# A change to a kernel

A Trainium2 kernel in raw Bass. Each change is traced through the code before it is run; then its result is given, and at the end why.

## The inputs

The reference program's inputs, by name, type and shape:

~~~text
x: float32 [32, 32, 128]
ctx_1024: float32 [32, 257, 128]
mask_1x1xSxS2_ik1: int32 [1, 1, 32, 257]
L0_xattn_Wq: float32 [128, 128]
L0_xattn_Wk: float32 [128, 128]
L0_xattn_Wv: float32 [128, 128]
L0_xattn_Wo: float32 [128, 128]
L0_xattn_bo: float32 [128]
L0_attn_q1_w: float32 [128, 128]
L0_attn_q1_b: float32 [128]
L0_attn_k1_w: float32 [128, 128]
L0_attn_k1_b: float32 [128]
L0_attn_k2_w: float32 [128, 128]
L0_attn_k2_b: float32 [128]
L0_attn_gw_w: float32 [8, 1]
L0_attn_gw_b: float32 [1]
L0_attn_sw_w: float32 [8, 1]
L0_attn_sw_b: float32 [1]
L0_attn_cp_w: float32 [128, 128]
L0_attn_cp_b: float32 [128]
L0_ffn_router_w: float32 [16, 128]
L0_ffn_bias: float32 [16]
L0_ffn_gate_w: float32 [16, 128, 128]
L0_ffn_up_w: float32 [16, 128, 128]
L0_ffn_down_w: float32 [16, 128, 128]
L0_ffn_sh_gate_w: float32 [128, 256]
L0_ffn_sh_up_w: float32 [128, 256]
L0_ffn_sh_down_w: float32 [256, 128]
L1_xattn_wq: float32 [128, 128]
L1_xattn_bq: float32 [128]
L1_xattn_wk: float32 [128, 128]
L1_xattn_bk: float32 [128]
L1_xattn_wv: float32 [128, 128]
L1_xattn_bv: float32 [128]
L1_xattn_wo: float32 [128, 128]
L1_xattn_bo: float32 [128]
L1_xattn_wnq: float32 [8, 8]
L1_xattn_bnq: float32 [8]
L1_xattn_wnk: float32 [8, 8]
L1_xattn_bnk: float32 [8]
L1_xattn_temperature: float32 [16, 1, 1]
L1_xattn_gamma: float32 [128]
L1_attn_w_qkv: float32 [384, 128]
L1_attn_w_proj: float32 [128, 128]
L1_attn_b_proj: float32 [128]
L1_attn_w_dwc: float32 [128, 3]
L1_attn_b_dwc: float32 [128]
L1_ffn_Wq: float32 [128, 128]
L1_ffn_routers: float32 [255, 128]
L1_ffn_leaf_keys: float32 [256, 128]
L1_ffn_leaf_values: float32 [256, 128]
L1_ffn_Wout_w: float32 [128, 128]
L1_ffn_Wout_b: float32 [128]
L2_attn_Wq: float32 [128, 128]
L2_attn_Wk: float32 [128, 128]
L2_attn_Wv: float32 [128, 128]
L2_attn_Wo: float32 [128, 128]
L2_attn_lambda_q1: float32 [8]
L2_attn_lambda_k1: float32 [8]
L2_attn_lambda_q2: float32 [8]
L2_attn_lambda_k2: float32 [8]
L2_ffn_Wg: float32 [128, 16]
L2_ffn_w1: float32 [16, 128, 512]
L2_ffn_w2: float32 [16, 512, 128]
L3_xattn_Wq: float32 [128, 128]
L3_xattn_b_q: float32 [128]
L3_xattn_Wk: float32 [128, 128]
L3_xattn_b_k: float32 [128]
L3_xattn_Wv: float32 [128, 128]
L3_xattn_b_v: float32 [128]
L3_xattn_Wo: float32 [128, 128]
L3_xattn_b_o: float32 [128]
L3_attn_Wk: float32 [128, 128]
L3_attn_Wq: float32 [128, 128]
L3_attn_Wv: float32 [128, 128]
L3_attn_Wo: float32 [128, 128]
L3_attn_bo: float32 [128]
L3_attn_kln_w: float32 [8]
L3_attn_kln_b: float32 [8]
L3_attn_qln_w: float32 [8]
L3_attn_qln_b: float32 [8]
L3_ffn_gate_w: float32 [128, 8]
L3_ffn_gate_b: float32 [8]
L3_ffn_w1: float32 [8, 128, 512]
L3_ffn_b1: float32 [8, 512]
L3_ffn_w2: float32 [8, 512, 128]
L3_ffn_b2: float32 [8, 128]
L3_ffn_ws1: float32 [128, 512]
L3_ffn_bs1: float32 [512]
L3_ffn_ws2: float32 [512, 128]
L3_ffn_bs2: float32 [128]
~~~

## The kernel

This version passes the check below. Parts that the changes do not touch are left out, as marked.

~~~python
from contextlib import ExitStack
import numpy as np
import concourse.bass as bass
from concourse import mybir
F32 = mybir.dt.float32
BF16 = mybir.dt.bfloat16
I32 = mybir.dt.int32
ALU = mybir.AluOpType
ACT = mybir.ActivationFunctionType
AX = mybir.AxisListType
P = 128
B, Q = 32, 32
T = B * Q
KEYS = 257
NT = T // P
HB = 512
HALVES = (0, 1)
# ... lines 18 to 57 left out
def constant_blocks():
# ... lines 59 to 67 left out
    blocks = {
# ... lines 69 to 86 left out
        "key_back": np.broadcast_to(np.arange(KEYS)[None, :] - 512.0, (P, KEYS)),
        "slot_iota": np.broadcast_to(np.arange(T)[None, :], (P, T)),
        "slot_of": p + P * np.arange(NT)[None, :],
        "until": p <= c,
        "before16": np.broadcast_to((np.arange(16)[None, :] < np.arange(16)[:, None]).reshape(1, 256), (P, 256)),
        "rest16": np.broadcast_to(15.0 - np.arange(16)[None, :], (P, 16)),
# ... lines 93 to 97 left out
        "expert_back": np.broadcast_to(np.arange(16)[None, :] - 64.0, (P, 16)),
    }
    return {k: np.ascontiguousarray(v, dtype=np.float32) for k, v in blocks.items()}
def part_selectors(n):
    r = np.arange(3 * n)[None, :, None] % n == np.arange(n)[:, None, None]
    return np.ascontiguousarray(np.broadcast_to(r, (n, 3 * n, P))).astype(mybir.dt.np(BF16))
# ... lines 104 to 110 left out
FAMILIES = {
# ... lines 112 to 124 left out
    "block_y": [(n + "_y", 4) for n in ("l0x", "l2a", "l3a")],
    "block_s_read": [(n + "_s_read", 4) for n in ("l0x", "l2a", "l3a")],
# ... lines 127 to 133 stand in the diff
    "operands_prepared": [("l0a_gb", 1), ("l2a_ls", 1)],
    "queries_ready": [("l0a_qp", 2), ("l1a_qf", 2), ("l2a_qrope", 2), ("l3a_qn", 2)],
# ... lines 136 to 138 left out
    "units_weighted": [("l0f_mix", 32), ("l3f_mix", 64)],
# ... lines 140 to 150 left out
    "summed": [("l1x_var", 2), ("l2a_var", 2)],
    "turned": [("l0a_tr", 4), ("l1f_t", 4), ("l2f_xt", 1)],
# ... lines 153 to 161 stand in the diff
    "counts_ready": [("l1a_num", 2), ("l2f_pre", 1)],
    "gates_multiplied": [("l1f_g", 4), ("l2f_row", 2)],
# ... lines 164 to 167 left out
    "second_masked": [("l0b_masked", 8), ("l2x_hit", 8)],
    "second_kept": [("l0b_pt", 4), ("l2x_sim", 8)],
# ... lines 170 to 179 stand in the diff
        ("ls", 2), ("el", 2), ("tl", 2), ("att", 5))},
}
# ... lines 182 to 187 left out
def build(nc, io):
    ctx = ExitStack()
    with ctx:
        def sb(name, shape, dt=F32):
            return ctx.enter_context(nc.sbuf_tensor(name, shape, dt))
        sems = {}
        def sem(name):
            name = FAMILY.get(name, (name, 0))[0]
            if name not in sems:
                sems[name] = ctx.enter_context(nc.semaphore(name))
            return sems[name]
        def since(name, n):
            return n + FAMILY.get(name, (name, 0))[1]
        ps = ctx.enter_context(nc.psum_tensor("ps", [P, 8, HB], F32))
# ... lines 202 to 204 left out
        X = sb("X", [P, T])
        XN = sb("XN", [P, T])
        SCRATCH = sb("SCRATCH", [P, 6, T])
        A0, A1, A2, A3, A4, A5 = (SCRATCH[:, i, :] for i in range(6))
        TOK = sb("TOK", [P, NT, P])
        CT32 = sb("CT32", [P, B, Q])
# ... lines 211 to 221 left out
        DIFF = sb("DIFF", [P, 2, 16, Q])
        ST = sb("ST", [P, 4, 64])
        def cst(name):
            a, n = CONST_COLS[name]
            return CST[:, a:a + n]
# ... lines 227 to 230 left out
        def half(x, h):
            return x[:, h * HB:(h + 1) * HB]
        def tile4(x, t):
            return x[:, t * P:(t + 1) * P].rearrange("p (b q) -> p b q", b=4)
        def over(x, axis, n):
            y = x.unsqueeze(axis)
            shape = list(y.shape)
            shape[axis] = n
            return y.broadcast_to(shape)
# ... lines 240 to 250 left out
        PX = sb("PX", [P, 2, 4, KEYS])
        CONVW = sb("CONVW", [P, 3])
        ROUT = sb("ROUT", [P, 255])
        WG2 = sb("WG2", [P, 16])
# ... lines 255 to 261 stand in the diff
            return m
        def inverse_tensor(pe, name, n, sq, mat, banks, between=None):
# ... lines 264 to 275 left out
            for h in HALVES:
                pe.wait_ge(sem(name + "_inv"), since(name + "_inv", 2 * n + h + 1))
                for t in range(4):
                    root = ROOT[:, h, t:t + 1].broadcast_to([P, P]) if k == 1 else half(sq, h)[:, t * P:(t + 1) * P]
                    m = pe.transpose(ps[:, banks[1] + h, t * P:(t + 1) * P], root, cst("ident"))
                m.then_inc(sem(name + "_spread"), 1)
        def inverse_scalar(act, name, n, mat, bank, eps):
            for h in HALVES:
                act.wait_ge(sem(name + "_var"), since(name + "_var", 2 * n + h + 1))
                w4 = 4 * P // GROUPS[mat]
                act.activation(ROOT[:, h, 0:w4], ps[:, bank + h, 0:w4], ACT.Sqrt, bias=eps).then_inc(sem(name + "_sd"), 1)
# ... lines 287 to 302 left out
        def norm_scalar(act, name, n, xc, sq, mat, eps, bank=0, between=None):
# ... lines 304 to 310 left out
            inverse_scalar(act, name, n, mat, bank + 2, eps)
            if between:
                between(1)
        def norm_vector(dve, name, n, src, xc, sq, mat, out, out_ready, bank=0, between=None):
            for h in HALVES:
                dve.wait_ge(sem(name + "_mean"), since(name + "_mean", 2 * n + h + 1))
                dve.tensor_tensor(half(xc, h), half(src, h), ps[:, bank + h, :], ALU.subtract).then_inc(sem(name + "_xc"), 1)
# ... lines 318 to 322 left out
            for h in HALVES:
                dve.wait_ge(sem(name + "_spread"), since(name + "_spread", 2 * n + h + 1))
                dve.tensor_tensor(half(out, h), half(xc, h), ps[:, bank + h, :], ALU.mult).then_inc(sem(out_ready), 1)
# ... lines 326 to 331 left out
        def project(pe, weight, src, banks, done, waits=()):
            for h in HALVES:
                for name, count in waits:
                    pe.wait_ge(sem(name), since(name, count + h))
                pe.matmul(ps[:, banks[h], :], weight, half(src, h), start=True, stop=True).then_inc(sem(done), 1)
# ... lines 337 to 395 left out
        def block_softmax_vector(dve, name, out):
            for u in range(PAIRS + 2):
                if u < PAIRS:
# ... lines 399 to 408 left out
                    dve.tensor_tensor(sm3, s3, over(mx3, 3, Q), ALU.subtract).then_inc(sem(name + "_s_read"), 1)
                if 1 <= u <= PAIRS:
# ... lines 411 to 413 left out
                    total, inv = ST[:, 1, 0:32], ST[:, 2, 0:32]
# ... lines 415 to 457 left out
        def heads_products(pe, masked, other, u, after=None):
# ... lines 459 to 462 left out
            for b in range(8):
                n = 8 * u + b
                for g in range(4):
                    m = pe.matmul(ps[:, g, b * Q:(b + 1) * Q], masked[32 * g:32 * g + 32, n, :],
                                  other[32 * g:32 * g + 32, n * Q:(n + 1) * Q], start=(after is None), stop=True,
                                  skip_group_check=True)
# ... lines 469 to 505 left out
        def heads_vector(dve, name, out):
            for u in range(PAIRS + 2):
                if u < PAIRS:
# ... lines 509 to 514 left out
                    dve.tensor_tensor(sm, s4, over(mx, 3, Q), ALU.subtract).then_inc(sem(name + "_s_read"), 1)
# ... lines 516 to 554 left out
        def l0x_scalar(act):
# ... lines 556 to 559 left out
            for h in HALVES:
                act.wait_ge(sem("l0x_k"), since("l0x_k", h + 1))
                act.copy(half(A3, h), ps[:, 6 + h, :]).then_inc(sem("l0x_kc"), 1)
# ... lines 563 to 568 left out
        def l0x_vector(dve):
# ... lines 570 to 573 left out
            dve.wait_ge(sem("ld_small"), since("ld_small", 16 * SMALL_LOADS))
# ... lines 575 to 600 left out
        RT = sb("RT", [P, 12, P])
        def half_tok(x, h):
            return x[:, 4 * h:4 * h + 4, :].rearrange("p t c -> p (t c)")
        def l0a_tensor(pe):
            def vtile(u):
                if u >= 2:
                    pe.wait_ge(sem("l0a_vs"), since("l0a_vs", u - 1))
                heads_values_tensor(pe, 4 + u % 2, XN, cst("ident"), u).then_inc(sem("l0a_hv"), 1)
# ... lines 609 to 627 left out
            pe.matmul(ps[:, 6, P:2 * P], cst("until_row"), RT[:, 0, :], start=True, stop=True).then_inc(sem("l0a_c"), 1)
# ... lines 629 to 639 left out
            for u in range(PAIRS + 2):
# ... lines 641 to 658 left out
                if 1 <= u <= PAIRS:
# ... lines 660 to 663 left out
                    heads_values_tensor(pe, 6 + n % 2, A1, cst("ident"), n).then_inc(sem("l0b_hv"), 1)
# ... lines 665 to 676 left out
        def l0a_scalar(act):
# ... lines 678 to 683 left out
            act.activation(RT[:, 0, :], ps[:, 6, 0:P], ACT.Sigmoid, bias=vec("L0_attn_gw_b")).then_inc(sem("l0a_gs"), 1)
# ... lines 685 to 688 left out
            act.activation(RT[:, 1, :], ps[:, 7, 0:P], ACT.Sigmoid, bias=vec("L0_attn_sw_b")).then_inc(sem("l0a_rs"), 1)
            act.wait_ge(sem("l0a_gmax"), since("l0a_gmax", 1))
            act.activation(RT[:, 0, :], RT[:, 0, :], ACT.Ln).then_inc(sem("l0a_ln"), 1)
            vtile(0)
            act.wait_ge(sem("l0a_cum"), since("l0a_cum", 1))
            act.activation(RT[:, 2, :], RT[:, 2, :], ACT.Exp).then_inc(sem("l0a_gc"), 1)
# ... lines 695 to 701 left out
        def l0a_vector(dve):
# ... lines 703 to 711 left out
            dve.tensor_scalar(RT[:, 0, :], RT[:, 0, :], 1e-6, None, ALU.max).then_inc(sem("l0a_gmax"), 1)
# ... lines 713 to 720 left out
            dve.tensor_scalar(RT[:, 2, :], ps[:, 6, P:2 * P], -30.0, 30.0, ALU.max, ALU.min).then_inc(sem("l0a_cum"), 1)
# ... lines 722 to 730 left out
            for h in HALVES:
                c = slice(64 * h, 64 * h + 64)
                dve.tensor_tensor(wide(half(A2, h)), over(RT[:, 4, c], 2, HD), over(RT[:, 1, c], 2, HD),
                                  ALU.mult).then_inc(sem("l0a_wide"), 1)
                dve.tensor_copy(wide(half_tok(TOK, h)), over(RT[:, 3, c], 2, HD)).then_inc(sem("l0a_wide"), 1)
# ... lines 736 to 755 left out
            for u in range(PAIRS + 2):
                if u < PAIRS:
                    keep(PTH[:, u % 2], "l0a", u)
                if 1 <= u <= PAIRS:
# ... lines 760 to 764 left out
                    dve.tensor_tensor(batches(A1[:, c])[:, :, 0:Q - 1], batches(XN[:, c])[:, :, 1:Q],
                                      batches(A2[:, c])[:, :, 0:Q - 1], ALU.subtract).then_inc(sem("l0a_et"), 1)
# ... lines 767 to 780 left out
            spread(pool, "l0b", A5, "l0a_k2s", 0, MASKEDB)
            spread(pool, "l0a", A3, "l0a_kp")
# ... lines 783 to 794 stand in the diff
            before = cst("before16").rearrange("p (j i) -> p j i", i=16)[:, 0:n, 0:n]
            dve.tensor_tensor(m, over(values, 2, n), over(values, 3, n), ALU.is_ge)
# ... lines 797 to 799 left out
            rows, cols = RT[:, 10, 0:NT * n].rearrange("p (t j) -> p t j", t=NT), RT[:, 11, 0:NT * n].rearrange("p (t j) -> p t j", t=NT)
            dve.tensor_reduce(rows, m, AX.X, ALU.add)
            dve.tensor_reduce(cols, m.rearrange("p t j i -> p t i j"), AX.X, ALU.add)
            dve.drain()
            dve.tensor_tensor(rows, rows, cols, ALU.subtract)
# ... lines 805 to 822 stand in the diff
        def route_tensor(pe, weight, n, bank=0, tiles=range(NT)):
# ... lines 824 to 840 stand in the diff
            def gate(e, h):
# ... lines 842 to 849 left out
            def gate_up(e):
                if e in (2, 10):
                    pe.wait_ge(sem("l0f_w%d" % (1 + e // 10)), since("l0f_w%d" % (1 + e // 10), 16))
# ... lines 853 to 864 stand in the diff
                        pe.wait_ge(sem("l0f_unit"), since("l0f_unit", 2 * e + h + 1))
                    else:
                        pe.wait_ge(sem("l0f_mix"), since("l0f_mix", 2 * e - 3 + h))
                    pe.matmul(ps[:, 6 + h, :], EW[:, e, 2, :], half(UNIT[:, e % UNITS], h), start=(e == 0), stop=(e == E0 - 1),
                              skip_group_check=True).then_inc(sem("l0f_down"), 1)
# ... lines 870 to 876 left out
            for e in range(2, LEAD + 1):
# ... lines 878 to 893 stand in the diff
            act.wait_ge(sem("l0f_logits"), since("l0f_logits", 2))
# ... lines 895 to 901 stand in the diff
                        act.wait_ge(sem("l0f_unit"), since("l0f_unit", 2 * e - 3 + h))
                    act.activation(half(SILU[:, e % 2], h), ps[:, h, :], ACT.Silu).then_inc(sem("l0f_silu"), 1)
                for h in HALVES:
                    act.wait_ge(sem("l0f_up"), since("l0f_up", 2 * e + h + 1))
                    act.copy(half(UP[:, e % 2], h), ps[:, 2 + h, :]).then_inc(sem("l0f_upc"), 1)
        def l0f_vector(dve):
            ln_vector(dve, 2)
            dve.tensor_copy(IDB[:], cst("ident"))
            dve.wait_ge(sem("l0f_scores"), since("l0f_scores", 1))
            scores, s = tiles(0), tiles(1)
            dve.tensor_tensor(s, scores, over(ROW[:, 0:16], 1, NT), ALU.add)
            dve.drain()
            four = RT[:, 1, :].rearrange("p (g a b) -> p g a b", a=2, b=2)
            hi, lo = (RT[:, k, 0:64].rearrange("p (g a) -> p g a", a=2) for k in (2, 3))
# ... lines 916 to 918 left out
            top, low, second = RT[:, 4, 0:32], RT[:, 5, 0:32], RT[:, 6, 0:32]
# ... lines 920 to 928 left out
            grank = tiles(7, 4)
            rank(dve, tiles(4, 4), grank, 4, big[:, 0:P])
            dve.tensor_scalar(grank, grank, 2.0, None, ALU.is_lt)
            dve.drain()
            s4 = RT[:, 1, :].rearrange("p (g e) -> p g e", e=4)
            masked = RT[:, 8, :].rearrange("p (g e) -> p g e", e=4)
            gate4 = over(RT[:, 7, 0:32], 2, 4)
            dve.tensor_tensor(masked, s4, gate4, ALU.mult)
            dve.drain()
            dve.tensor_scalar(RT[:, 7, 0:32], RT[:, 7, 0:32], 1.0, None, ALU.subtract)
# ... lines 939 to 941 left out
            chosen = tiles(9)
            rank(dve, tiles(8), chosen, 16, big)
            dve.tensor_scalar(chosen, chosen, 4.0, None, ALU.is_lt)
            dve.drain()
            dve.tensor_tensor(chosen, chosen, scores, ALU.mult)
            dve.drain()
            total = RT[:, 2, 0:NT]
            dve.tensor_reduce(total, chosen, AX.X, ALU.add)
            dve.drain()
            dve.tensor_scalar(total, total, 1e-20, None, ALU.add)
            dve.drain()
            dve.reciprocal(total, total)
# ... lines 954 to 964 stand in the diff
            for r in range(2):
                rows = slice(64 * r, 64 * r + 32)
                dve.tensor_copy(QUADS[rows], over(MBIAS[rows, 0:2 * P].rearrange("p (c k) -> p c k", c=2), 2, 4))
                dve.tensor_copy(MAXR[rows].rearrange("p k (h q) -> p k h q", h=8), over(over(cst("q_of")[rows], 1, 8), 1, 2))
            dve.tensor_tensor(ROWS[:], over(cst("eight_row"), 2, P), over(cst("head_row"), 1, 8), ALU.mult)
            for e in range(2, E0):
# ... lines 971 to 978 stand in the diff
        def l0f_gpsimd(pool):
            for e in range(E0):
# ... lines 981 to 987 left out
        def l0f_sync(sp):
            def experts(k, a, b):
                sp.dma_start(EW[:, a:b].rearrange("p e a n -> p e (a n)"),
                             io["l0f_w"][a:b].rearrange("e p c -> p e c")).then_inc(sem("l0f_w%d" % k), 16)
# ... lines 992 to 1000 stand in the diff
        VALL = part_of_turns(0, "p (b c) -> p b c", b=B, c=2 * P)
# ... lines 1002 to 1004 left out
        OUTS = PX[:].rearrange("p r g k -> p (r g k)")[:, 0:2 * HB].rearrange("p (r c) -> p r c", r=2)
        SUMS = PX[:].rearrange("p r g k -> p (r g k)")[:, 2 * HB:3 * HB].rearrange("p (r c) -> p r c", r=2)
        QUADS = sb("QUADS", [P, 2, 4, P], BF16)
        ROWS = sb("ROWS", [P, 8, P], BF16)
        MAXP = sb("MAXP", [P, 2, P], BF16)
        MAXR = sb("MAXR", [P, 2, 2 * P], BF16)
        NEGP = sb("NEGP", [P, 3, P], BF16)
        LEFTQ = sb("LEFTQ", [P, 16])
# ... lines 1013 to 1015 left out
        def ctx_loads(sp, n):
            for d in range(B // 2):
# ... lines 1018 to 1023 stand in the diff
        def kv_tensor(pe, n, wk, wv, b):
            r, p = b % 8, b % 2
            if p == 0:
                pe.wait_ge(sem(n + "_c%d" % (r // 2)), since(n + "_c%d" % (r // 2), 16 * (b // 8) + 16))
# ... lines 1028 to 1069 left out
        def parts_gpsimd(pool, n, k):
# ... lines 1071 to 1074 left out
            left = LEFTQ[:].rearrange("p (b r s) -> p b r s", b=4, r=2)
            rows = MAXP[:, k % 2, :].rearrange("p (r z) -> p r z", r=2)[:, :, 32:56]
# ... lines 1077 to 1085 left out
            pool.tensor_copy(parts[:, 2], left).then_inc(sem(n + "_pt"), 1)
            pool.drain()
        def turn_tensor(pe, n, k):
            pe.wait_ge(sem(n + "_pt"), since(n + "_pt", k + 1))
            pe.wait_ge(sem(n + "_mx"), since(n + "_mx", min(4 * k + 5, B)))
            pe.matmul(ps[:, 0, 3 * P:4 * P], MAXP[:, k % 2, :], IDB[:], start=True, stop=True).then_inc(sem(n + "_tu"), 1)
        def turn_vector(dve, n, k):
            dve.wait_ge(sem(n + "_tu"), since(n + "_tu", k + 1))
            for r in range(2):
                rows = slice(64 * r + 32, 64 * r + 64)
# ... lines 1096 to 1098 left out
        def turned_tensor(pe, n, masked, b):
# ... lines 1100 to 1108 left out
            if masked:
                for c in range(2):
                    for r in range(2):
                        rows = slice(64 * r, 64 * r + 64)
                        m = pe.matmul(ps[:, 4 + r, c * 2 * P:(c + 1) * 2 * P], QUADS[rows, c, b % 4, :], MAXR[rows, b // 4 % 2, :],
                                      start=False, stop=True, skip_group_check=True)
            else:
                for r in range(2):
                    rows = slice(64 * r + 32, 64 * r + 64)
# ... lines 1118 to 1125 left out
        def values_tensor(pe, n, b):
            m, s = b // 2, b % 2 * P
            bank = 6 + m % 2
# ... lines 1129 to 1163 left out
        def product_gpsimd(pool, n):
            pool.wait_ge(sem(n + "_kev"), since(n + "_kev", B))
            pool.tensor_tensor(A0.rearrange("p (b q) -> p b q", q=Q), A1.rearrange("p (b q) -> p b q", q=Q),
                               KALL[:, :, KEYS - 1:KEYS].broadcast_to([P, B, Q]), ALU.mult).then_inc(sem(n + "_pr"), 1)
# ... lines 1168 to 1278 left out
                    last_tensor(pe, "l1x", w("L1_xattn_wv"), w("L1_xattn_wo"), "L1_xattn_bv")
                for b in range(*SEGMENTS[segment]):
                    kv_tensor(pe, "l1x", WNK[:], w("L1_xattn_wv"), b)
            ln_tensor(pe, 3, kv)
            project(pe, WNQ[:], XN, (2, 3), "l1x_qa", [("xn_ready", 7)])
            ctx_tensor(pe, "l1x", WNK[:], w("L1_xattn_wv"), True)
# ... lines 1285 to 1287 left out
            inverse_tensor(pe, "l1x", 0, A1, "mean", (2, 4))
# ... lines 1289 to 1336 left out
        CUBE = part_of_shared(2048, "p (x t c) -> p x t c", x=2, t=NT, c=P)
# ... lines 1338 to 1342 left out
        def l1a_tensor(pe):
# ... lines 1344 to 1389 left out
            for h in HALVES:
# ... lines 1391 to 1395 left out
                pe.matmul(out[:, :, 0:Q - 1], WCONV[:, 2, :], y[:, :, 1:Q], start=False, stop=True,
                          skip_group_check=True).then_inc(sem("l1a_out"), 1)
        def l1a_scalar(act):
# ... lines 1399 to 1402 left out
            for h in HALVES:
                squares(0, h, 2 * h + 1)
                act.wait_ge(sem("l1a_r"), since("l1a_r", 2 * h + 2))
                act.copy(VTOK[:, 4 * h:4 * h + 4, :], ps[:, 4 - 4 * h:8 - 4 * h, 2 * P:3 * P]).then_inc(sem("l1a_vc"), 1)
# ... lines 1407 to 1414 left out
            for h in HALVES:
                act.wait_ge(sem("l1a_qs"), since("l1a_qs", h + 1))
                act.copy(half(A0, h), ps[:, 2 + h, :]).then_inc(sem("l1a_q2"), 1)
                act.wait_ge(sem("l1a_num"), since("l1a_num", h + 1))
                act.copy(half(A2, h), ps[:, 4 + h, :]).then_inc(sem("l1a_y"), 1)
        def l1a_vector(dve):
# ... lines 1421 to 1436 left out
            for h in HALVES:
                cube, total = half_tok(CUBE[:, 0], h), RT[:, 0, 64 * h:64 * h + 64]
# ... lines 1439 to 1445 left out
                dve.tensor_tensor(heads(half_tok(POS[:, 0], h)), heads(cube), over(total, 2, HD), ALU.mult).then_inc(sem("l1a_kf"), 1)
# ... lines 1447 to 1451 left out
            for h in HALVES:
                cube, mixed = half_tok(CUBE[:, 1], h), half_tok(POS[:, 1], h)
                own, total = (RT[:, 1 + k, 64 * h:64 * h + 64] for k in range(2))
# ... lines 1455 to 1471 left out
                dve.tensor_tensor(heads(cube), heads(cube), over(total, 2, HD), ALU.mult).then_inc(sem("l1a_qf"), 1)
# ... lines 1473 to 1500 left out
        def roots_scalar(act, t, bank):
            act.wait_ge(sem("l2x_np"), since("l2x_np", t + 1))
            act.activation(RNB[:, t, :], ps[:, bank, 0:KEYS], ACT.Sqrt).then_inc(sem("l2x_nr"), 1)
# ... lines 1504 to 1532 left out
        def l1f_scalar(act):
# ... lines 1534 to 1551 left out
            for h in HALVES:
                act.wait_ge(sem("l1f_r"), since("l1f_r", h + 1))
                act.copy(half(A1, h), ps[:, h, :]).then_inc(sem("l1f_rc"), 1)
# ... lines 1555 to 1573 left out
        def l2x_sync(sp):
            sp.wait_ge(sem("x_ready"), since("x_ready", 10))
            for t in range(NT):
                if t >= 4:
                    sp.wait_ge(sem("l2x_pv"), since("l2x_pv", t - 3))
                sp.dma_start(CX[:, t % 4], io["ctx"][:, 4 * t:4 * t + 4, :]).then_inc(sem("l2x_c%d" % (t % 4)), 16)
                sp.dma_start(CTOK[:, t % 4], io["ctx_tok"][:, 4 * t:4 * t + 4]).then_inc(sem("l2x_c%d" % (t % 4)), 16)
                if t == 3:
                    for b in range(4):
                        sp.dma_start(LASTB[32 * b:32 * b + 32].rearrange("p t n -> p (t n)"),
                                     io["ctx_last"][b:b + 1, :].broadcast_to([32, T])).then_inc(sem("l2x_last"), 16)
        def l2x_tensor(pe):
            ln_tensor(pe, 6)
            pe.wait_ge(sem("xn_ready"), since("xn_ready", 14))
            for t in range(NT + 2):
# ... lines 1589 to 1615 left out
                if t >= 2:
# ... lines 1617 to 1620 left out
                    pe.transpose(ps[:, 7, 0:P], FOUND[:, p, :], cst("ident")).then_inc(sem("l2x_tr"), 1)
        def l2x_scalar(act):
# ... lines 1623 to 1625 left out
            for t in range(NT + 1):
                if t >= 1:
# ... lines 1628 to 1631 left out
                    act.copy(HITT[:, p].rearrange("p c n -> p (c n)"), ps[:, 4 + p, 0:2 * P]).then_inc(sem("l2x_hc"), 1)
# ... lines 1633 to 1700 left out
        def l2a_scalar(act):
# ... lines 1702 to 1704 left out
            for h in HALVES:
                act.wait_ge(sem("l2a_q"), since("l2a_q", h + 1))
                act.copy(half(A0, h), ps[:, 4 + h, :]).then_inc(sem("l2a_qc"), 1)
            for h in HALVES:
                act.wait_ge(sem("l2a_k"), since("l2a_k", h + 1))
                act.copy(half(A1, h), ps[:, 6 + h, :]).then_inc(sem("l2a_kc"), 1)
            for h in HALVES:
                act.wait_ge(sem("l2a_v"), since("l2a_v", h + 1))
                act.copy(half_tok(TOK, h), ps[:, h, :]).then_inc(sem("l2a_vc"), 1)
# ... lines 1714 to 1719 left out
        def l2a_vector(dve):
# ... lines 1721 to 1730 left out
            def rotate(x, bank, k, out, done, scale):
                for h in HALVES:
                    dve.wait_ge(sem(done[0]), since(done[0], h + 1))
# ... lines 1734 to 1743 left out
                    dve.drain().then_inc(sem(done[1]), 1)
# ... lines 1745 to 1851 left out
        def l2f_scalar(act):
            ln_scalar(act, 8)
            act.wait_ge(sem("l2f_lg"), since("l2f_lg", 1))
            act.activation(RT[:, 1, :], RT[:, 0, :], ACT.Exp).then_inc(sem("l2f_e"), 1)
            act.wait_ge(sem("l2f_xt"), since("l2f_xt", 1))
            act.copy(XPARTS[:, 0], ps[:, 4:6, :].rearrange("p h (t c) -> p (h t) c", t=4)).then_inc(sem("l2f_xp"), 1)
            for r in range(1, 3):
                act.wait_ge(sem("l2f_xl"), since("l2f_xl", r))
                act.copy(XPARTS[:, r], as_tiles((A5, A3)[r - 1])).then_inc(sem("l2f_xp"), 1)
# ... lines 1861 to 1865 left out
            for h in HALVES:
                act.wait_ge(sem("l2f_ds"), since("l2f_ds", h + 1))
                act.copy(half(A0, h), ps[:, 6 + h, :]).then_inc(sem("l2f_dc"), 1)
# ... lines 1869 to 1875 left out
        def l2f_vector(dve):
# ... lines 1877 to 1880 left out
            mx, total, idx, loc, far, base = (RT[:, 4, 16 * k:16 * k + NT] for k in range(6))
# ... lines 1882 to 1888 left out
            dve.tensor_tensor(logit, lg, over(mx, 2, 16), ALU.subtract).then_inc(sem("l2f_lg"), 1)
# ... lines 1890 to 1897 left out
            dve.tensor_tensor(as_tiles(A5), ps[:, 4:6, :].rearrange("p h (t c) -> p (h t) c", t=4), XPARTS[:, 0],
                              ALU.subtract).then_inc(sem("l2f_xl"), 1)
# ... lines 1900 to 1913 left out
            for t in range(NT):
                dve.tensor_scalar(DISPATCH[:, t, :], cst("slot_iota"), slot[:, t:t + 1], None,
                                  ALU.is_equal).then_inc(sem("l2f_disp"), 1)
                if t == 3:
                    dve.wait_ge(sem("l2f_xp"), since("l2f_xp", 2))
                    dve.tensor_tensor(as_tiles(A3), as_tiles(A5), XPARTS[:, 1], ALU.subtract).then_inc(sem("l2f_xl"), 1)
# ... lines 1920 to 1922 left out
            for j in range(DUOS):
                left, y = A4[:, 0:P], ps[:, 4 + j % 2, 0:P]
# ... lines 1925 to 1941 left out
        def l2f_sync(sp):
            def load(j, at, name):
                q = j % 4
                sp.dma_start(W8[:, 2 * q:2 * q + 2, at:at + 512],
                             io["l2f_w"][2 * j:2 * j + 2, :, at:at + 512].rearrange("e p c -> p e c")).then_inc(sem("l2f_%s%d" % (name, q)), 16)
# ... lines 1947 to 2006 left out
        def l3a_scalar(act):
# ... lines 2008 to 2011 left out
            for h in HALVES:
                act.wait_ge(sem("l3a_q"), since("l3a_q", h + 1))
                act.copy(half(A3, h), ps[:, 4 + h, :]).then_inc(sem("l3a_qc"), 1)
            for h in HALVES:
                act.wait_ge(sem("l3a_k"), since("l3a_k", h + 1))
                act.copy(half(A4, h), ps[:, 6 + h, :]).then_inc(sem("l3a_kc"), 1)
# ... lines 2018 to 2037 left out
        E3 = 9
# ... lines 2039 to 2052 stand in the diff
                if n >= 2:
                    pe.wait_ge(sem("l3f_gelu"), since("l3f_gelu", 2 * n - 3 + h))
                pe.matmul(ps[:, 2 * (n % 2) + h, :], w3(n // 4)[:, n % 4 * P:(n % 4 + 1) * P], half(XN, h),
                          start=True, stop=True).then_inc(sem("l3f_h"), 1)
            def hidden_both(n):
                if n == 4:
                    pe.wait_ge(sem("l3f_w1"), since("l3f_w1", 16))
                if n == N3 - 4:
# ... lines 2061 to 2072 stand in the diff
                        pe.wait_ge(sem("l3f_gelu"), since("l3f_gelu", 2 * n + h + 1))
                    else:
                        pe.wait_ge(sem("l3f_mix"), since("l3f_mix", 2 * n - 7 + h))
                    pe.matmul(ps[:, 6 + h, :], w3(n // 4)[:, 512 + n % 4 * P:512 + (n % 4 + 1) * P], half(UNIT3[:, n % 8], h),
                              start=(n == 0), stop=(n == N3 - 1), skip_group_check=True).then_inc(sem("l3f_down"), 1)
# ... lines 2078 to 2081 left out
                hidden(0, h)
            hidden_both(1)
# ... lines 2084 to 2113 stand in the diff
                        act.wait_ge(sem("l3f_down"), since("l3f_down", 2 * (n - 8) + h + 1))
                    act.activation(half(UNIT3[:, n % 8], h), ps[:, 2 * (n % 2) + h, :], ACT.Gelu,
# ... lines 2116 to 2131 stand in the diff
            dve.tensor_tensor(logit, ps[:, 4, 0:64].rearrange("p (t e) -> p t e", t=NT), over(ROW[:, 16:24], 1, NT), ALU.add)
            dve.drain()
            dve.tensor_reduce(mx, logit, AX.X, ALU.max)
            dve.drain()
            dve.tensor_tensor(less, logit, over(mx, 2, 8), ALU.subtract).then_inc(sem("l3f_lg"), 1)
            chosen = tiles(9, 8)
            rank(dve, logit, chosen, 8, SCRATCH[:, 0, 0:512])
            dve.tensor_scalar(chosen, chosen, 2.0, None, ALU.is_lt)
            dve.drain()
            dve.wait_ge(sem("l3f_e"), since("l3f_e", 1))
            dve.tensor_tensor(chosen, chosen, ex, ALU.mult)
            dve.drain()
            dve.tensor_reduce(total, chosen, AX.X, ALU.add)
            dve.drain()
# ... lines 2146 to 2161 stand in the diff
        def l3f_sync(sp):
            sp.wait_ge(sem("x_ready"), since("x_ready", 22))
# ... lines 2164 to 2172 stand in the diff
                 (l1a_tensor, l1a_scalar, l1a_vector, nothing, None),
                 (l1f_tensor, l1f_scalar, l1f_vector, nothing, None),
# ... lines 2175 to 2182 left out
        def _(sp):
            first = 4
            sp.dma_start(WTS[:, 0:first, :], io["weights"][:, 0:first, :]).then_inc(sem("ld_w0"), 16)
            sp.dma_start(CT32[:], io["ctx32"]).then_inc(sem("ld_ctx32"), 16)
            sp.dma_start(CST[:, 0:EARLY], io["constants"][:, 0:EARLY]).then_inc(sem("ld_cst"), 16)
            sp.dma_start(VEC[:], io["vectors"]).then_inc(sem("ld_cst"), 16)
            sp.dma_start(X[:], io["x"]).then_inc(sem("ld_x"), 16)
            sp.dma_start(CST[:, EARLY:], io["constants"][:, EARLY:]).then_inc(sem("ld_small"), 16)
            sp.dma_start(LASTT[:], io["ctx_last_t"]).then_inc(sem("ld_small"), 16)
            sp.dma_start(WTS[:, first:, :], io["weights"][:, first:, :]).then_inc(sem("ld_w1"), 16)
            sp.dma_start(RW0[:], io["rw0"]).then_inc(sem("ld_small"), 16)
# ... lines 2194 to 2201 stand in the diff
            sp.dma_start(WNQ[:], io["wnq"]).then_inc(sem("ld_small"), 16)
            sp.dma_start(WNK[:], io["wnk"]).then_inc(sem("ld_small"), 16)
            for g in range(4):
                sp.dma_start(MASKI[32 * g:32 * g + 32, :], io["mask"]).then_inc(sem("ld_small"), 16)
# ... lines 2206 to 2209 left out
            sp.dma_start(io["out"], X[:]).then_inc(sem("stored"), 16)
# ... lines 2211 to 2232 left out
def kernel(**inputs):
# ... lines 2234 to 2237 left out
    arrays["x"] = f["x"].reshape(T, P).T
    ctx = f["ctx_1024"]
    arrays["ctx32"] = ctx[:, :Q].transpose(2, 0, 1)
    square = [f[n].T if flip else f[n] for n, flip in WEIGHTS]
    qkv = f["L1_attn_w_qkv"]
    square += [qkv[i * P:(i + 1) * P].T for i in range(3)]
# ... lines 2244 to 2282 left out
    feeds, io = {}, {}
    for name, x in arrays.items():
        x = np.ascontiguousarray(x)
        feeds["in_" + name] = x
        io[name] = nc.dram_tensor("in_" + name, x.shape, mybir.dt.from_np(x.dtype), kind="ExternalInput").ap()
    io["last_rows"] = nc.dram_tensor("last_rows", (B, P), F32).ap()
    io["out"] = nc.dram_tensor("out_x", (P, T), F32, kind="ExternalOutput").ap()
# ... lines 2290 to 2292 left out
~~~

## The check

Each version is built for the chip and then run in the instruction-level simulator with its race detector on. The run must end, and the outputs must be finite and agree with the reference within bounds. A version can fail by a data race, a semaphore race, a deadlock, NaN or inf, wrong values, a read of memory that it has not written, or a refusal by the build. The simulator fills memory that was never written with NaN and refuses most reads of bytes that still belong to an earlier tile. The race detector takes semaphore waits and drains, with what follows from them, as order. Queue order serves between TensorE's matmuls and transposes, except in the row-tile case below; on another engine it does not order a compute instruction's write after an earlier compute instruction's read, whatever the distance. It also counts as data races, when nothing orders them, two engines on one PSUM bank and 32-partition quadrant, reads included; two matmuls from different row tiles of one tiling mode into one bank and quadrant; and two Pool instructions in which different Q7 cores both read or both write the same 16 partitions, the cores being counted from each operand's start partition. A wait on an engine's compute instruction covers its earlier compute instructions. Most reads of SBUF or PSUM bytes last written under another tensor's name are refused, padding included.

## Change 1, to the kernel above

~~~diff
--- before.py
+++ after.py
@@ -127,7 +127,7 @@
     "block_exp": [(n + "_exp", 4) for n in ("l0x", "l2a", "l3a")],
     "heads_values": [("l0x_hv", 4), ("l0a_hv", 4), ("l3a_hv", 4)],
     "values_spread": [("l0x_vs", 4), ("l0a_vs", 4), ("l3a_vs", 4)],
-    "combine_parts": [("l0f_parts", 1), ("l3f_parts", 1)],
+    "combine_ready": [("l0f_comb", 1), ("l3f_comb", 1)],
     "combine_turned": [("l0f_turned", 2), ("l3f_turned", 2)],
     "combine_copied": [("l0f_combt", 2), ("l3f_combt", 2)],
     "router_logits": [("l0f_logits", 2), ("l2f_logits", 1), ("l3f_logits", 2)],
@@ -153,9 +153,8 @@
     "expert_units": [("l0f_gate", 36), ("l2f_h", 16), ("l3f_h", 72)],
     "expert_w0": [("l0f_w0", 16), ("l2f_w0", 32), ("l3f_w0", 16)],
     "expert_w1": [("l0f_w1", 16), ("l2f_w1", 32), ("l3f_w1", 16)],
-    "selectors_loaded": [("l0f_sel", 16), ("l3f_sel", 16)],
+    "weight_rows": [("l0f_rows", 16), ("l3f_rows", 16)],
     "experts_added": [("l0f_down", 36), ("l3f_down", 72)],
-    "weights_spread": [("l0f_weight", 32), ("l3f_weight", 16)],
     "products_copied": [("l1a_q2", 2), ("l2f_rowc", 2)],
     "group_multiplied": [("l1a_w", 2), ("l2f_y", 8)],
     "group_taken": [("l1a_m", 2)],
@@ -170,10 +169,10 @@
     "second_outputs": [("l0b_o", 4), ("l2x_pv", 8)],
     "second_taken": [("l0b_o_read", 4), ("l2x_x", 8)],
     "second_values": [("l0b_vs", 4), ("l2x_hc", 8)],
-    "ctx_c0": [("l1x_c0", 64), ("l2x_c0", 64), ("l2f_v0", 32), ("l3x_c0", 64)],
-    "ctx_c1": [("l1x_c1", 64), ("l2x_c1", 64), ("l2f_v1", 32), ("l3x_c1", 64)],
-    "ctx_c2": [("l1x_c2", 64), ("l2x_c2", 64), ("l2f_v2", 32), ("l3x_c2", 64)],
-    "ctx_c3": [("l1x_c3", 64), ("l2x_c3", 64), ("l2f_v3", 32), ("l3x_c3", 64)],
+    "ctx_c0": [("l0f_c0", 64), ("l1x_c0", 64), ("l2x_c0", 64), ("l2f_v0", 32), ("l3x_c0", 64), ("l3f_c0", 32)],
+    "ctx_c1": [("l0f_c1", 64), ("l1x_c1", 64), ("l2x_c1", 64), ("l2f_v1", 32), ("l3x_c1", 64), ("l3f_c1", 32)],
+    "ctx_c2": [("l0f_c2", 64), ("l1x_c2", 64), ("l2x_c2", 64), ("l2f_v2", 32), ("l3x_c2", 64), ("l3f_c2", 32)],
+    "ctx_c3": [("l0f_c3", 64), ("l1x_c3", 64), ("l2x_c3", 64), ("l2f_v3", 32), ("l3x_c3", 64), ("l3f_c3", 32)],
     **{"ctx_" + s: [("l1x_" + s, n), ("l3x_" + s, n)] for s, n in (
         ("k", B), ("kev", B), ("kv", B), ("vev", B), ("vl", 1), ("vlc", 1), ("q0", 2), ("qb", 8), ("a", B), ("mx", B),
         ("pt", 8), ("tu", 8), ("ng", 8), ("st", B), ("ex", B), ("od", B), ("fx", 16), ("yo", 16), ("pr", 1), ("nt", 1),
@@ -255,7 +254,7 @@
         WG3 = sb("WG3", [P, 8])
         RW0 = sb("RW0", [P, 16])
         ROW = sb("ROW", [P, 32])
-        SMALL_LOADS = 18
+        SMALL_LOADS = 16
         def by_columns(pe, out, lhs, rhs):
             for c in range(0, P, 32):
                 m = pe.matmul(out[c:c + 32], lhs[:, c:c + 32], rhs, start=True, stop=True)
@@ -783,12 +782,13 @@
         NEG_LAMBDA = sb("NEG_LAMBDA", [P, 1])
         E0 = 18
         EW = part_of_turns(0, "p (e a n) -> p e a n", e=E0, a=3, n=P)
-        SEL = PX[:].rearrange("p r g k -> p (r g k)").bitcast(BF16)[0:54, 0:E0 * P].rearrange("p (e c) -> p e c", e=E0)
+        COMBR = PX[:].rearrange("p r g k -> p (r g k)")[:, 0:T]
+        ROWS_OUT = nc.dram_tensor("combine_rows", (16, T), F32).ap()
+        SPREAD = (PX[:].rearrange("p r g k -> p (r g k)")[:, T:2 * T], TOK[:].rearrange("p t c -> p (t c)"),
+                  CT32[:].rearrange("p b q -> p (b q)"), DIFF[:].rearrange("p r h q -> p (r h q)"))
         UNITS = 8
         UNIT = part_of_shared(0, "p (u t) -> p u t", u=UNITS, t=T)
         SILU, UP = (SCRATCH[:, i:i + 2, :] for i in (2, 4))
-        PARTS = sb("PARTS", [P, NT, 54], BF16)
-        COMBT = sb("COMBT", [P, T], BF16)
         IDB = sb("IDB", [P, P], BF16)
         def rank(dve, values, out, n, big):
             m = big.rearrange("p (t j i) -> p t j i", t=NT, i=n)
@@ -805,18 +805,6 @@
             dve.drain()
             dve.tensor_tensor(out, rows, over(cst("rest16")[:, 16 - n:16], 1, NT), ALU.add)
             dve.drain()
-        def split_parts(dve, comb, n, done):
-            left = RT[:, 10, 0:NT * n] if n <= 16 else RT[:, 10:12, :].rearrange("p a b -> p (a b)")[:, 0:NT * n]
-            left = left.rearrange("p (t e) -> p t e", t=NT)
-            dve.tensor_copy(PARTS[:, :, 0:n], comb)
-            dve.drain()
-            dve.tensor_tensor(left, comb, PARTS[:, :, 0:n], ALU.subtract)
-            dve.drain()
-            dve.tensor_copy(PARTS[:, :, n:2 * n], left)
-            dve.drain()
-            dve.tensor_tensor(left, left, PARTS[:, :, n:2 * n], ALU.subtract)
-            dve.drain()
-            dve.tensor_copy(PARTS[:, :, 2 * n:3 * n], left).then_inc(sem(done), 1)
         def tiles(i, n=16, count=1):
             x = RT[:, i:i + count, :].rearrange("p a b -> p (a b)")
             return x[:, 0:NT * n].rearrange("p (t e) -> p t e", t=NT)
@@ -824,17 +812,25 @@
             for t in tiles:
                 m = by_columns(pe, ps[:, bank, t * n:(t + 1) * n], XN[:, t * P:(t + 1) * P], weight)
             return m
-        def turn_parts_tensor(pe, rows, name, bank=0):
-            pe.wait_ge(sem(name + "_parts"), since(name + "_parts", 1))
+        def turn_weights_tensor(pe, comb, n, name, bank=0):
+            pe.wait_ge(sem(name + "_comb"), since(name + "_comb", 1))
             for t in range(NT):
-                m = pe.matmul(ps[0:rows, bank + t // 4, (t % 4) * P:(t % 4 + 1) * P], PARTS[:, t, 0:rows], IDB[:], start=True, stop=True)
+                m = pe.matmul(ps[0:n, bank + t // 4, (t % 4) * P:(t % 4 + 1) * P], comb[:, t, :], cst("ident"), start=True, stop=True)
                 if t % 4 == 3:
                     m.then_inc(sem(name + "_turned"), 1)
-        def turn_parts_scalar(act, rows, name, bank=0):
+        def turn_weights_scalar(act, n, name, bank=0):
             for h in HALVES:
                 act.wait_ge(sem(name + "_turned"), since(name + "_turned", h + 1))
-                act.copy(half(COMBT, h)[0:rows], ps[0:rows, bank + h, :]).then_inc(sem(name + "_combt"), 1)
-        LEAD = 6
+                act.copy(half(COMBR, h)[0:n], ps[0:n, bank + h, :]).then_inc(sem(name + "_combt"), 1)
+        def spread_weights(sp, name, first, n, per):
+            sp.wait_ge(sem(name + "_combt"), since(name + "_combt", 2))
+            sp.dma_start(ROWS_OUT[0:n], COMBR[first:first + n, :]).then_inc(sem(name + "_rows"), 16)
+            sp.wait_ge(sem(name + "_rows"), since(name + "_rows", 16))
+            for k in range(n):
+                if k >= 4:
+                    sp.wait_ge(sem(name + "_mix"), since(name + "_mix", per * (k - 3)))
+                sp.dma_start(SPREAD[k % 4], ROWS_OUT[k:k + 1, :].broadcast_to([P, T])).then_inc(sem(name + "_c%d" % (k % 4)), 16)
+        LEAD = 7
         def l0f_tensor(pe):
             ln_tensor(pe, 2)
             pe.wait_ge(sem("ld_small"), since("ld_small", 16 * SMALL_LOADS))
@@ -853,12 +849,6 @@
                 for h in HALVES:
                     gate(e, h)
                 up(e)
-            def select(e):
-                for h in HALVES:
-                    if e >= 3:
-                        pe.wait_ge(sem("l0f_mix"), since("l0f_mix", 2 * e - 5 + h))
-                    pe.matmul(ps[:, 4 + h, :], SEL[:, e, :], half(COMBT, h)[0:54], start=True,
-                              stop=True).then_inc(sem("l0f_weight"), 1)
             def down(e):
                 for h in HALVES:
                     if e < 2:
@@ -878,16 +868,11 @@
                 if e < 4:
                     down(e - 2)
                 gate_up(e)
-            pe.wait_ge(sem("l0f_sel"), since("l0f_sel", 16))
-            turn_parts_tensor(pe, 54, "l0f", 4)
+            turn_weights_tensor(pe, tiles(3, E0, 2)[:, :, 2:E0], 16, "l0f", 4)
             gate_up(LEAD + 1)
-            pe.wait_ge(sem("l0f_combt"), since("l0f_combt", 2))
-            select(2)
             for e in range(2, E0):
                 if e + LEAD < E0:
                     gate_up(e + LEAD)
-                if e + 1 < E0:
-                    select(e + 1)
                 down(e)
         def l0f_scalar(act):
             ln_scalar(act, 2)
@@ -895,7 +880,7 @@
             act.activation(RT[:, 0, :], ps[:, 4, 0:P], ACT.Sigmoid).then_inc(sem("l0f_scores"), 1)
             for e in range(E0):
                 if e == LEAD + 1:
-                    turn_parts_scalar(act, 54, "l0f", 4)
+                    turn_weights_scalar(act, 16, "l0f", 4)
                 for h in HALVES:
                     act.wait_ge(sem("l0f_gate"), since("l0f_gate", 2 * e + h + 1))
                     if e >= 2:
@@ -954,11 +939,8 @@
             dve.drain()
             dve.tensor_tensor(chosen, chosen, over(total, 2, 16), ALU.mult)
             comb = tiles(3, E0, 2)
-            dve.memset(comb[:, :, 0:2], 1.0)
-            dve.drain()
-            dve.tensor_scalar(comb[:, :, 2:E0], chosen, 2.5, None, ALU.mult)
-            dve.drain()
-            split_parts(dve, comb, E0, "l0f_parts")
+            dve.drain()
+            dve.tensor_scalar(comb[:, :, 2:E0], chosen, 2.5, None, ALU.mult).then_inc(sem("l0f_comb"), 1)
             dve.tensor_scalar(MBIAS[:], MASKI[:], 0.0, MASKED_OUT, ALU.is_equal, ALU.mult)
             dve.tensor_copy(QUADS[:], over(over(cst("quad_row"), 2, P), 1, 2))
             dve.drain()
@@ -971,8 +953,10 @@
                 for h in HALVES:
                     unit = half(UNIT[:, e % UNITS], h)
                     dve.wait_ge(sem("l0f_unit"), since("l0f_unit", 2 * e + h + 1))
-                    dve.wait_ge(sem("l0f_weight"), since("l0f_weight", 2 * e - 3 + h))
-                    dve.tensor_tensor(unit, unit, ps[:, 4 + h, :], ALU.mult).then_inc(sem("l0f_mix"), 1)
+                    if h == 0:
+                        c = "l0f_c%d" % ((e - 2) % 4)
+                        dve.wait_ge(sem(c), since(c, 16 * ((e - 2) // 4) + 16))
+                    dve.tensor_tensor(unit, unit, half(SPREAD[(e - 2) % 4], h), ALU.mult).then_inc(sem("l0f_mix"), 1)
             for h in HALVES:
                 dve.wait_ge(sem("l0f_down"), since("l0f_down", 2 * E0 - 1 + h))
                 dve.tensor_tensor(half(X, h), ps[:, 6 + h, :], half(X, h), ALU.add).then_inc(sem("x_ready"), 1)
@@ -992,9 +976,9 @@
             sp.wait_ge(sem("x_ready"), since("x_ready", 4))
             experts(0, 0, 2)
             experts(1, 2, 10)
-            sp.dma_start(SEL, io["l0f_sel"].rearrange("e p c -> p e c")).then_inc(sem("l0f_sel"), 16)
             sp.wait_ge(sem("l0b_o"), since("l0b_o", PAIRS))
             experts(2, 10, E0)
+            spread_weights(sp, "l0f", 0, 16, 2)
         RING = 4
         LAG = 6
         CB = PTXB[:].rearrange("p (b k) -> p b k", b=8)
@@ -1018,6 +1002,8 @@
                 if d >= RING:
                     sp.wait_ge(sem(n + "_kv"), since(n + "_kv", 2 * (d - RING) + 2))
                 r = d % RING
+                if n == "l1x" and d < RING:
+                    sp.wait_ge(sem("l0f_mix"), since("l0f_mix", 2 * (12 + d) + 1))
                 if n == "l3x" and d < RING:
                     sp.wait_ge(sem("l2f_y"), since("l2f_y", DUOS - RING + 1 + d))
                 sp.dma_start(CB[:, 2 * r:2 * r + 2, :], io["ctx"][:, 2 * d:2 * d + 2, :]).then_inc(sem(n + "_c%d" % r), 16)
@@ -2039,14 +2025,12 @@
         W3 = part_of_turns(0, "p (e c) -> p e c", e=E3 - 1, c=1024)
         W3L = SHARED[:, 8192:9216]
         BIAS3 = sb("BIAS3", [P, E3, 4])
-        SEL3 = PX[:].rearrange("p r g k -> p (r g k)").bitcast(BF16)[0:3 * E3, 0:E3 * P].rearrange("p (e c) -> p e c", e=E3)
         UNIT3 = part_of_shared(0, "p (u t) -> p u t", u=8, t=T)
-        AHEAD = 7
+        AHEAD = 8
         N3 = 4 * E3
         def w3(e):
             return W3[:, e, :] if e < E3 - 1 else W3L
-        B2 = sb("B2", [3 * E3, P])
-        B2P = sb("B2P", [3 * E3, 3, P], BF16)
+        B2 = sb("B2", [E3, P])
         def l3f_tensor(pe):
             ln_tensor(pe, 11)
             def hidden(n, h):
@@ -2061,12 +2045,6 @@
                     pe.wait_ge(sem("l3f_wl"), since("l3f_wl", 16))
                 for h in HALVES:
                     hidden(n, h)
-            def select(e):
-                for h in HALVES:
-                    if e >= 2:
-                        pe.wait_ge(sem("l3f_mix"), since("l3f_mix", 8 * (e - 1) - 1 + h))
-                    pe.matmul(ps[:, 4 + h, :], SEL3[:, e, :], half(COMBT, h)[0:3 * E3], start=True,
-                              stop=True).then_inc(sem("l3f_weight"), 1)
             def down(n):
                 for h in HALVES:
                     if n < 4:
@@ -2084,30 +2062,25 @@
             for n in range(4):
                 down(n)
                 hidden_both(n + 2)
-            for n in range(6, AHEAD + 3):
+            for n in range(6, AHEAD):
                 hidden_both(n)
-            turn_parts_tensor(pe, 3 * E3, "l3f", 4)
-            hidden_both(AHEAD + 3)
-            pe.wait_ge(sem("l3f_sel"), since("l3f_sel", 16))
-            pe.wait_ge(sem("l3f_combt"), since("l3f_combt", 2))
-            select(1)
-            for h in HALVES:
-                for k in range(3):
-                    pe.matmul(ps[:, 6 + h, :], B2P[:, k, :], half(COMBT, h)[0:3 * E3], start=False, stop=False,
-                              skip_group_check=True)
+            turn_weights_tensor(pe, tiles(3, E3), E3, "l3f", 4)
+            for n in range(AHEAD, AHEAD + 4):
+                hidden_both(n)
+            for h in HALVES:
+                pe.wait_ge(sem("l3f_combt"), since("l3f_combt", h + 1))
+                pe.matmul(ps[:, 6 + h, :], B2[:], half(COMBR, h)[0:E3], start=False, stop=False, skip_group_check=True)
             for n in range(4, N3):
                 if n + AHEAD < N3:
                     hidden_both(n + AHEAD)
                 down(n)
-                if n % 4 == 3 and n < N3 - 1:
-                    select(n // 4 + 1)
         def l3f_scalar(act):
             ln_scalar(act, 11)
             act.wait_ge(sem("l3f_lg"), since("l3f_lg", 1))
             act.activation(tiles(2, 8), tiles(1, 8), ACT.Exp).then_inc(sem("l3f_e"), 1)
             for n in range(N3):
-                if n == AHEAD + 3:
-                    turn_parts_scalar(act, 3 * E3, "l3f", 4)
+                if n == AHEAD:
+                    turn_weights_scalar(act, E3, "l3f", 4)
                 for h in HALVES:
                     act.wait_ge(sem("l3f_h"), since("l3f_h", 2 * n + h + 1))
                     if n >= 8:
@@ -2116,16 +2089,6 @@
                                    bias=BIAS3[:, n // 4, n % 4:n % 4 + 1]).then_inc(sem("l3f_gelu"), 1)
         def l3f_vector(dve):
             ln_vector(dve, 11)
-            dve.tensor_copy(B2P[:, 0, :], B2[:])
-            dve.drain()
-            dve.tensor_tensor(B2[:], B2[:], B2P[:, 0, :], ALU.subtract)
-            dve.drain()
-            dve.tensor_copy(B2P[:, 1, :], B2[:])
-            dve.drain()
-            dve.tensor_tensor(B2[:], B2[:], B2P[:, 1, :], ALU.subtract)
-            dve.drain()
-            dve.tensor_copy(B2P[:, 2, :], B2[:])
-            dve.drain()
             logit, less, ex, comb = tiles(0, 8), tiles(1, 8), tiles(2, 8), tiles(3, E3)
             mx, total = RT[:, 5, 0:NT], RT[:, 5, 16:16 + NT]
             dve.wait_ge(sem("l3f_logits"), since("l3f_logits", 2))
@@ -2146,16 +2109,15 @@
             dve.reciprocal(total, total)
             dve.memset(comb[:, :, 0:1], 1.0)
             dve.drain()
-            dve.tensor_tensor(comb[:, :, 1:E3], chosen, over(total, 2, 8), ALU.mult)
-            dve.drain()
-            split_parts(dve, comb, E3, "l3f_parts")
+            dve.tensor_tensor(comb[:, :, 1:E3], chosen, over(total, 2, 8), ALU.mult).then_inc(sem("l3f_comb"), 1)
             for n in range(4, N3):
                 for h in HALVES:
                     unit = half(UNIT3[:, n % 8], h)
-                    if n % 4 == 0:
-                        dve.wait_ge(sem("l3f_weight"), since("l3f_weight", n // 2 - 1 + h))
+                    if n % 4 == 0 and h == 0:
+                        c = "l3f_c%d" % ((n // 4 - 1) % 4)
+                        dve.wait_ge(sem(c), since(c, 16 * ((n // 4 - 1) // 4) + 16))
                     dve.wait_ge(sem("l3f_gelu"), since("l3f_gelu", 2 * n + h + 1))
-                    dve.tensor_tensor(unit, unit, ps[:, 4 + h, :], ALU.mult).then_inc(sem("l3f_mix"), 1)
+                    dve.tensor_tensor(unit, unit, half(SPREAD[(n // 4 - 1) % 4], h), ALU.mult).then_inc(sem("l3f_mix"), 1)
             for h in HALVES:
                 dve.wait_ge(sem("l3f_down"), since("l3f_down", 2 * N3 - 1 + h))
                 dve.tensor_tensor(half(X, h), ps[:, 6 + h, :], half(X, h), ALU.add).then_inc(sem("x_ready"), 1)
@@ -2164,9 +2126,9 @@
             sp.dma_start(BIAS3[:], io["l3f_w"][:, :, 1024:1028].rearrange("e p c -> p e c")).then_inc(sem("l3f_w0"), 16)
             sp.dma_start(W3[:, 0, :], io["l3f_w"][0][:, 0:1024]).then_inc(sem("l3f_w0"), 16)
             sp.dma_start(W3[:, 1:, :], io["l3f_w"][1:E3 - 1, :, 0:1024].rearrange("e p c -> p e c")).then_inc(sem("l3f_w1"), 16)
-            sp.dma_start(SEL3, io["l3f_sel"].rearrange("e p c -> p e c")).then_inc(sem("l3f_sel"), 16)
             sp.wait_ge(sem("x_ready"), since("x_ready", 24))
             sp.dma_start(W3L, io["l3f_w"][E3 - 1][:, 0:1024]).then_inc(sem("l3f_wl"), 16)
+            spread_weights(sp, "l3f", 1, E3 - 1, 8)
         parts = [(l0x_tensor, l0x_scalar, l0x_vector, l0x_gpsimd, None), (l0a_tensor, l0a_scalar, l0a_vector, l0a_gpsimd, None),
                  (l0f_tensor, l0f_scalar, l0f_vector, l0f_gpsimd, l0f_sync),
                  (l1x_tensor, l1x_scalar, l1x_vector, l1x_gpsimd, l1x_sync),
@@ -2194,8 +2156,7 @@
             sp.dma_start(ROW[:], io["rows"]).then_inc(sem("ld_small"), 16)
             sp.dma_start(WG2[:], io["wg2"]).then_inc(sem("ld_small"), 16)
             sp.dma_start(WG3[:], io["wg3"]).then_inc(sem("ld_small"), 16)
-            for k in range(3):
-                sp.dma_start(B2[k * E3:(k + 1) * E3, :], io["b2"]).then_inc(sem("ld_small"), 16)
+            sp.dma_start(B2[:], io["b2"]).then_inc(sem("ld_small"), 16)
             sp.dma_start(CONVW[:], io["convw"]).then_inc(sem("ld_small"), 16)
             sp.dma_start(ROUT[:], io["rout"]).then_inc(sem("ld_small"), 16)
             sp.dma_start(LROW[:].rearrange("p a d -> p (a d)"), io["lrow"]).then_inc(sem("ld_small"), 16)
~~~

### Trace

1. The diff in order.
   - Families: `combine_parts` becomes `combine_ready`, `selectors_loaded` becomes `weight_rows`, and `weights_spread` goes. `ctx_c0..3` gains `l0f_c*` (64) in front and `l3f_c*` (32) at the end.
   - `SMALL_LOADS` goes from 18 to 16.
   - `SEL`, `PARTS`, `COMBT` and `split_parts` go. `COMBR`, DRAM `ROWS_OUT` and four `SPREAD` buffers (PX, TOK, CT32, DIFF) arrive.
   - The turn becomes fp32 into banks 4 and 5, with `spread_weights` on SP. `LEAD` is 7.
   - l0f: `select` goes, and DVE multiplies by SBUF `SPREAD`.
   - `ctx_loads` gains an `l0f_mix` wait for l1x.
   - l3f: `SEL3` and `B2P` go, `B2` is `[9,P]`, `AHEAD` is 8, and the weights come by DMA.
   - Prologue: one `B2` load replaces three.

2. Sizes. PX has 2·4·257 = 2056 floats per partition. `COMBR` takes 0:1024 and `SPREAD[0]` takes 1024:2048, so they are disjoint and inside. TOK is 8·128 = 1024, CT32 is 32·32 = 1024, DIFF is 2·16·32 = 1024. Three SBUF tensors vanish and none is added. `B2` loads fall by two, and 18 − 2 = 16 matches the constant.

3. l0f weights. `comb = tiles(3, E0, 2)` is 8·18 = 144 floats of RT rows 3 and 4. `chosen` is drained before `comb[:, :, 2:E0]` is written, and that write increments `l0f_comb`. Columns 0 and 1 are no longer written. Are they read? The turn takes `[:, :, 2:E0]`, so no. The stationary operand is `[128,16]` fp32, the moving one is `ident` fp32, and the output is `ps[0:16, 4 or 5, ...]` in 128-column pieces. Four pieces fill one 2 KiB bank. That is legal and keeps fp32 weights. Bank 4 earlier held logits read by ACT's Sigmoid. DVE waited `l0f_scores` before it made comb, and PE waits comb, so that read precedes the turn.

4. ACT copies `ps[0:n]` to `COMBR[0:n]` at e = 8, once `turned` counts 1 and 2. Does PE reach the turn before it needs silu(8)? Its order is gate_up(0..7), turn, gate_up(8), then gate_up(9) at e = 2. With one gate bank per half, gate_up(9) needs silu(8), which ACT issues after the turn copies. Nothing in the turn needs DVE to have passed the mix loop. No cycle here.

5. Ring of eight units with `LEAD` 7. At e = 2, PE has issued gate_up to 9 before down(2). silu(8) needs unit(6); silu(9) needs unit(7). At e = 4, gate_up(11) needs silu(10), hence unit(8), whose slot held unit 0, consumed by down(0) long before. Middle trip e = 8: gate_up(15) needs silu(14), hence unit(12), which needs down(4), already issued. Last: gate_up(17) at e = 10 needs silu(16), unit(14), down(6). The gpsimd lines on slot reuse are left out; the unit ring itself is unchanged.

6. `spread_weights(sp, "l0f", 0, 16, 2)`. SP waits combt 2, stores rows to DRAM, then waits `l0f_rows` 16 before reading DRAM back. The Trainium skill's page DMA: Bandwidth & Descriptors says that the full increment means the data has landed and that a shared queue is no substitute; this wait supplies it. For k = 4 SP waits mix 2·1 = 2, both halves of expert 2, which used slot 0. k = 15 waits 24, experts 2 to 13, covering k = 11. No slot is overwritten under a reader.

7. DVE waits. e = 2: `l0f_c0` ≥ 16. e = 6: c0 ≥ 32. e = 17: k = 15, c3 ≥ 64. Each slot has one DMA in flight, since its next is issued only after the earlier mix. Half 1 needs no new wait because one DMA filled both halves. Mix counts total 32, matching the family.

8. Could l1x context loads raise `ctx_c*` while DVE waits in l0f? For d = 0 SP waits `l0f_mix` 25, the first half of k = 12, which follows the DVE wait for c0 ≥ 64. d = 1, 2, 3 wait 27, 29, 31, matching k = 13, 14, 15. Each l1x increment on a semaphore therefore follows its last l0f wait. Sum for l0f is 4·16 = 64 per slot, so the `since` bases agree.

9. First writes into borrowed buffers. SP's DMA follows combt, hence ACT's e = 8 position, where ACT has already waited for unit(5) from Pool, and PE's in-order turn, and DVE's comb. Earlier l0a users on all four engines are behind that chain. Are CT32's contents needed after l0x? No printed line past l0x reads it; deciding lines could be among those left out. DIFF and TOK appear in printed code as scratch, and TOK is rewritten in l2a (`half_tok(TOK, h)`).

10. Reuse afterwards: l1x writes OUTS and SUMS over PX. COMBR's DMA read ended before the spreads, and DVE's last PX read is e = 14, before its l1x work. X of l0f is finished only after all downs, which need every mix.

11. Removed waits: `l0f_weight` guarded PSUM 4/5 reads that no longer exist; `l0f_sel` and `l3f_sel` guarded removed tensors. PE's l0f wait on combt is gone, and PE reads no COMBR there. Next PE writes to banks 4/5 come after it has waited for silu(8), which follows ACT's copies. `l0f_mix` is still awaited in `down` at 2e−3+h.

12. l3f comb: 8·9 = 72 floats. Memset of column 0, drain, then columns 1:9 with the increment; the drain covers the memset. Turn M = 9 into banks 4 and 5; bank 4's logits were read by DVE before comb. ACT copies rows 0:9. SP stores rows 1:9 to `ROWS_OUT[0:8]`. The l0f reads of that DRAM were awaited by DVE, and SP has passed `x_ready` 24 since.

13. l3f pipeline. PE issues hidden to 7, turn, 8..11, B2 matmuls, hidden(12), down(4). hidden(12) waits 21+h, gelu(10), which needs down(2). gelu(11) needs down(3). For general n, hidden(n+8) needs gelu(n+6), which needs down(n−2), already issued. ACT's turn at n = 8 needs hidden only to 7. Could the longer lead run out of slots? gelu(12) waits down(4), and hidden(12) does not wait for gelu(12), so PE proceeds to down(4).

14. Weights in l3f: n = 4 waits c0 ≥ 16, n = 20 (k = 4) c0 ≥ 32, n = 32 (k = 7) c3 ≥ 32. SP for k = 4 waits mix 8, all of k = 0. Total 8·4 = 32 per pair of DMAs, as declared, and mix ends at 64. The `W3L` load is issued before the spread, so hidden(32) is not stuck behind it.

15. Bias. `B2[9,P]` against `COMBR[0:9]` both start at partition 0, fp32, `start=False` after down(0) started banks 6 and 7, so the bits are set and the product adds. One term replaces three bf16 parts, the same sum. B2 was loaded under `ld_small`, which PE awaited in l0f. Rows 0:9 carry the weight 1 for expert 0. PE waits combt h+1 for each half.

16. Weighing. No fault was met in races, counters, banks or values. The riskiest new access is the reuse of `ctx_c*` between l0f spreads and l1x loads, closed by the `2 * (12 + d) + 1` wait; next is the overwrite of CT32, resting on unprinted lines. A pass is forecast.

Verdict before the run: it passes the check (chance of passing: 83 in 100).

### Result

The version passed the check. It also gave the right result on a Trainium2 chip.

## Why change 1 passed

A near version failed with a semaphore race:

~~~text
SemaphoreRace: DVE (I-9170) waits for semaphore $113 ctx_c0 >= 64, which can be met by SP (I-103) (incremented it to 64) and also by SP (I-110) (incremented it to 80): on hardware the wait may pass after either.
~~~

From that version to this one:

~~~diff
--- before.py
+++ after.py
@@ -1003,4 +1003,6 @@
                     sp.wait_ge(sem(n + "_kv"), since(n + "_kv", 2 * (d - RING) + 2))
                 r = d % RING
+                if n == "l1x" and d < RING:
+                    sp.wait_ge(sem("l0f_mix"), since("l0f_mix", 2 * (12 + d) + 1))
                 if n == "l3x" and d < RING:
                     sp.wait_ge(sem("l2f_y"), since("l2f_y", DUOS - RING + 1 + d))
~~~

The riskiest change is that l0f's weight broadcasts now count on the same `ctx_c0..3` semaphores as l1x's context loads. Each slot gets 4·16 = 64 in l0f. DVE's last wait on slot 0 is at e = 14 (k = 12), for 64.

After k = 15 SP has waited only for `l0f_mix` 24, which covers k = 0 to 11. It then enters `ctx_loads` with d = 0. In the near version nothing held that load, so it could raise `ctx_c0` to 80 while DVE still waited for 64. The message says exactly this: I-103 gives 64, I-110 gives 80. I-103 is likely the k = 12 broadcast and I-110 the d = 0 load. Three wait-and-DMA pairs between them fit the numbering.

The rule behind the message is that an increment which a wait does not count, but which could meet it in place of one that it counts, must be ordered after that wait or after the increments that it counts; the d = 0 load was ordered after neither. The Trainium skill's page DMA: Bandwidth & Descriptors gives the chip-side danger: two DMAs in flight on one semaphore can fill a count before the first has landed.

The added `sp.wait_ge(sem("l0f_mix"), since("l0f_mix", 2 * (12 + d) + 1))` asks for 25, 27, 29, 31. Each is the first half of k = 12 to 15, issued by DVE after its wait on that slot.

The trace in hindsight. The forecast was right. Step 8 decided it, with the right line and numbers.

Step 9 is false in "DIFF and TOK appear in printed code as scratch": apart from its declaration, DIFF appears only in `SPREAD`. Step 14 is false in "Total 8·4 = 32 per pair of DMAs": a slot takes 2 DMAs of 16, which is 32.

Step 9 on CT32 and step 5 on the unit ring rested partly on left-out lines, as did step 11 on PE's wait for silu(8). The pass settles the order and the values there for the simulator. The chip's right result shows that its run came out right, not that every timing does.

To carry over. When a change puts a new stream of DMAs on semaphores that the next phase also increments, check that the next phase's first increment on each one is held until the last wait of the earlier stream has passed, or until the increments which that wait counts have landed; guards on buffer reuse alone may stop short of it, as `l0f_mix` 24 did here.
